# A change to a kernel

A Trainium2 kernel in raw Bass. Each change is traced through the code before it is run; then its result is given, and at the end why.

## The kernel

This version passes the check below. Parts that the changes do not touch are left out, as marked.

~~~python
from contextlib import ExitStack
import concourse.bass as bass
from concourse import mybir
F32 = mybir.dt.float32
F16 = mybir.dt.float16
I32 = mybir.dt.int32
U32 = mybir.dt.uint32
ALU = mybir.AluOpType
ACT = mybir.ActivationFunctionType
AX = mybir.AxisListType
ds = bass.ds
P = 128
LN_EPS = 1e-5
ATTN_EPS = 1e-6
W_SCALE = 256.0
A_SCALE = 16.0
UNSCALE = 1.0 / (W_SCALE * A_SCALE)
LAG = 4
def decoder_layer(nc, x, ctx_in, attn_w, wq_in, bq_in, wk_in, bk_in, wv_in, bv_in,
                  fc_s, bfc_s, proj_s, bproj_s, wr_in, fc, bfc, proj, bproj, out):
    B, S, D = x.shape
    CK = ctx_in.shape[1]
    E, _, H = fc.shape
    T = B * S
    TB = S // P
    TILES = T // P
    DK = D // P
    FC = H // P
    BLK = S
    NSH = T // BLK
    NRT = 2 * T // BLK + E - 1
    NBLK = NSH + NRT
    ROW = D + E + 1
    HALVES = 2 * (E + 1)
    SCALE = float(D) ** -0.5
    PADS = 3
    PAD_STEPS = NRT // PADS
    assert NRT % 4 == 3 and NRT % PADS == 0 and PAD_STEPS == B - 3
    assert S == 256 and D == 256 and H == 1024 and CK <= P
    rows_dram = nc.dram_tensor("rows_by_expert", [NRT * BLK, ROW], F32).ap()
    x2_dram = nc.dram_tensor("x2_residual", [T, D], F32).ap()
    def tiles_of(ap, b):
        return ap.rearrange("(b t p) n -> b p t n", t=TB, p=P)[ds(b, 1)].rearrange("b p t n -> p (b t) n")
    out_rows = out.rearrange("b s d -> (b s) d")
    x_rows = x.rearrange("b s d -> (b s) d")
    with ExitStack() as stack:
        def sb(name, shape, dt):
            return stack.enter_context(nc.sbuf_tensor(name, shape, dt))
        def pb(name, shape, dt=F32):
            return stack.enter_context(nc.psum_tensor(name, shape, dt))
        def sem(name):
            return stack.enter_context(nc.semaphore(name))
        w1 = sb("w1_parts", [P, HALVES * 2048], F16)
        w2 = sb("w2_parts", [P, HALVES * 2048], F16)
# ... lines 55 to 57 left out
        stage1 = sb("stage_w1", [P, 1024], F32)
        stage2 = sb("stage_w2", [P, 4, 256], F32)
# ... lines 60 to 80 left out
        max8 = sb("max8", [P, TB, 8], F32)
        max8_at = sb("max8_at", [P, TB, 8], U32)
        top = sb("top_values", [P, TILES, 2], F32)
        top_f = sb("top_experts", [P, TILES, 2], F32)
        dest = sb("dest_rows", [P, 2, TILES], I32)
        blk_expert = sb("block_expert", [P, NRT], I32)
        FW = ROW * TB + 512 + 1024 + 512 + 1024 + 512 + 256
        fbuf = sb("expert_buffers", [P, FW], F32)
        at = [0]
        def cut(n):
            at[0] += n
            return fbuf[:, at[0] - n:at[0]]
        xrow = cut(ROW * TB).rearrange("p (t w) -> p t w", t=TB)
        x2blk = cut(512).rearrange("p (t n) -> p t n", t=TB)
        xT = [cut(512).bitcast(F16).rearrange("p (k l n) -> p k l n", k=DK, l=2) for _ in range(2)]
        g32 = [cut(256) for _ in range(2)]
        gs = [cut(256).bitcast(F16).rearrange("p (l n) -> p l n", l=2) for _ in range(4)]
        ybuf = cut(512).rearrange("p (t n) -> p t n", t=TB)
        b2blk = cut(256)
        gate = [sb(f"gate{i}", [P, TB], F32) for i in range(2)]
        token = [sb(f"token{i}", [P, TB], I32) for i in range(2)]
        last = (HALVES - 6) * 2048
        tail1 = w1[:, last:last + 4 * 2048].bitcast(F32)
        tail2 = w2[:, last:last + 4 * 2048].bitcast(F32)
        regions = [[tail1, 0, 4096], [tail2, 0, 4096], [fbuf, 0, FW]]
        def lend(n, pattern=None, **dims):
            for r in regions:
                if r[2] - r[1] >= n:
                    r[1] += n
                    ap = r[0][:, r[1] - n:r[1]]
                    return ap.rearrange(pattern, **dims) if pattern else ap
            raise ValueError("no room")
# ... lines 113 to 135 left out
        flat_stage = [stage1[:, :], stage2[:, :, :].rearrange("p c n -> p (c n)")]
        route = [[tail2, 0, 4096]]
        def scratch(n):
            route[0][1] += n
            return tail2[:, route[0][1] - n:route[0][1]]
        TE = TILES * E
        def te(ap):
            return ap.rearrange("p (t e) -> p t e", e=E)
        hot = [te(scratch(TE)) for _ in range(2)]
# ... lines 145 to 188 left out
        ypair = [bank_kv, bank_st]
        rowT_ps = bank7[:, :].bitcast(F16)
        s = {}
        for name in ("proj_loaded proj_hi proj_lo const_loaded x_loaded ctx_loaded w1_loaded w2_loaded x2_stored pads_stored "
                     "ident16_set ones_set ident_set pow_set biasT_done bias_ready "
                     "sums_step stats_step var_ready rstd_ready xn1_ready xn2_ready xn3_ready "
                     "t1_done t2_done t3_done t1_copied t2_copied t1_split t2_split t3_copied "
                     "kv_done q_done expk_ready v_copied expq_ready reluk_ready reluq_ready kfeat_ready qfeat_ready "
                     "state_done state_copied attn_done z_step x1_ready "
                     "ctxT_done ctxT_copied k2v2_done k2_ready v2_ready q2_done q2_ready "
                     "scores_done smax_step smax_ready p_ready rinv_ready pT_done pT_copied pv_done x2_ready "
                     "logits_done logits_copied max_step top_step top_ready hi_step xf_ready w1_hi w2_hi w1_lo w2_lo "
                     "route_step route_iota last_w1_loaded last_w2_loaded last_hi last_lo exp_gate counts_done picked_ready routed rows_sent "
                     "up_done gelu_done g_hi g_ready down_done y_read y_ready rowT_done xT_ready "
                     "meta_taken carried xrow_loaded x2blk_loaded b2_loaded y_stored y_added").split():
            s[name] = sem(name)
        block = stack.enter_context(nc.Block())
        def live(b):
            return not isinstance(b, int) or 0 <= b < B
        def got(eng, name, b):
            eng.wait_ge(s[name], b + 1)
        def got_if(eng, name, b):
            if isinstance(b, int):
                b = min(b, B - 1)
                if b < 0:
                    return
            eng.wait_ge(s[name], b + 1)
        def apart(eng):
            eng.wait_ge(s["ones_set"], 1)
        def steps(eng, step, first, end):
            for i in range(-2, first):
                step(i)
            with eng.Fori(first, end) as i:
                step(i)
            for i in range(end, B + LAG + 1):
                step(i)
        def half_of(i):
            if isinstance(i, int) and not LAG <= i < B:
                return 2 * E + i if i in (0, 1) else None
            return i - LAG
        def part_count(i):
            if isinstance(i, int) and not LAG <= i < B:
                return min(max(i, 0), 2)
            return i - (LAG - 2)
        def stream(eng, body):
            body(0, 0, False, None)
            body(1, 1, False, "shared")
            with eng.Fori(1, NSH // 2 - 1) as j:
                for c in range(2):
                    body(2 * j + c, c, False, "shared")
            body(NSH - 2, 0, False, "shared")
            body(NSH - 1, 1, False, "shared")
            body(NSH, 0, True, "shared")
            body(NSH + 1, 1, True, "routed")
            with eng.Fori(0, (NRT - 3) // 4) as j:
                for c in range(4):
                    body(4 * j + (NSH + 2 + c), c % 2, True, "routed", at_start=c == 0)
            body(NBLK - 1, 0, True, "routed", at_start=True)
        def is_last(G):
            return isinstance(G, int) and G == NBLK - 1
        def next_kind(G, routed):
            if is_last(G):
                return None
            return "routed" if routed or (isinstance(G, int) and G == NSH - 1) else "shared"
        w1_half = fc.rearrange("e (k p) f -> (e k) p f", p=P)
        w2_half = proj.rearrange("e (h c p) n -> (e h) p c n", p=P, c=4)
        @block.sync
        def _(sp):
            def load(dst, src):
                sp.dma_start(dst, src).then_inc(s["const_loaded"], 16)
            sp.dma_start(rows[:, 0:TB, 0:D], tiles_of(x_rows, 0)).then_inc(s["x_loaded"], 16)
            for k in range(DK):
                rows_k = slice(k * P, (k + 1) * P)
                sp.dma_start(flat_stage[k][:, 0:3 * D], attn_w[rows_k, :]).then_inc(s["proj_loaded"], 16)
                sp.dma_start(flat_stage[k][:, 3 * D:4 * D], wq_in[rows_k, :]).then_inc(s["proj_loaded"], 16)
            load(wk, wk_in.rearrange("(k p) n -> p k n", p=P))
            load(wv, wv_in.rearrange("(k p) n -> p k n", p=P))
# ... lines 266 to 272 left out
            w2_shared = proj_s.rearrange("(h c p) n -> h p c n", p=P, c=4)
            def load_half(half, before):
                shared = isinstance(half, int) and half >= 2 * E
                a = w1_shared[half - 2 * E] if shared else w1_half[ds(half, 1)].rearrange("a p f -> p (a f)")
                c = w2_shared[half - 2 * E] if shared else w2_half[ds(half, 1)].rearrange("a p c n -> p (a c) n")
                sp.wait_ge(s["w1_lo"], before)
                sp.dma_start(stage1[:, :], a).then_inc(s["w1_loaded"], 16)
                sp.wait_ge(s["w2_lo"], before)
                sp.dma_start(stage2[:, :, :], c).then_inc(s["w2_loaded"], 16)
            def step(i):
                if isinstance(i, int) and i == 0:
# ... lines 284 to 293 left out
                if (isinstance(b, int) and 1 <= b < B) or not isinstance(b, int):
                    sp.wait_ge(s["x_loaded"], b * 16)
                    sp.dma_start(rows[:, ds(b * TB, TB), 0:D], tiles_of(x_rows, b)).then_inc(s["x_loaded"], 16)
                if live(i - 1):
                    b = i - 1
# ... lines 299 to 309 left out
            sp.wait_ge(s["logits_done"], B)
            sp.wait_ge(s["pads_stored"], PAD_STEPS * 16)
            def load_b2(G, e):
                sp.wait_ge(s["y_read"], G)
                src = bproj_s.rearrange("(a n) -> a n", a=1) if isinstance(e, int) else bproj[ds(e, 1)]
                sp.dma_start(b2blk, src.broadcast_to([P, D])).then_inc(s["b2_loaded"], 16)
            def finish_shared(G):
                got(sp, "y_ready", G)
                sp.dma_start(tiles_of(out_rows, G), ybuf).then_inc(s["y_stored"], 16)
            def shared_block(G):
                if isinstance(G, int) and G == 0:
                    sp.wait_ge(s["x2_stored"], B * 16)
                else:
                    sp.wait_ge(s["y_ready"], G)
                sp.dma_start(x2blk, tiles_of(x2_dram, G)).then_inc(s["x2blk_loaded"], 16)
                load_b2(G, E)
                if not (isinstance(G, int) and G == 0):
                    finish_shared(G - 1)
            for G in range(3):
                shared_block(G)
            sp.wait_ge(s["routed"], 1)
            load_half(2 * E - 4, HALVES - 4)
            with sp.Fori(1, NSH // 2 - 1) as j:
                for c in range(2):
                    shared_block(2 * j + (1 + c))
            sp.wait_ge(s["rows_sent"], 2 * TILES * 16)
            def load_rows(n):
                sp.wait_ge(s["meta_taken"], n)
                sp.dma_start(xrow, tiles_of(rows_dram, n)).then_inc(s["xrow_loaded"], 16)
            def expert_of(n):
                return sp.value_load(blk_expert[0:1, ds(n, 1)], min_val=0, max_val=E - 1)
            load_rows(0)
            shared_block(NSH - 1)
            load_rows(1)
            load_b2(NSH, expert_of(0))
            finish_shared(NSH - 1)
            with sp.Fori(1, NRT - 1) as n:
                load_rows(n + 1)
                load_b2(n + NSH, expert_of(n))
            load_b2(NRT - 1 + NSH, expert_of(NRT - 1))
        @block.gpsimd
        def _(pool):
# ... lines 352 to 356 left out
            pool.affine_select(out=ident[:, :], in_=ident[:, :], compare_op=ALU.not_equal, fill=1.0,
                               base=0, pattern=[[-1, P]], channel_multiplier=1).then_inc(s["ident_set"], 1)
            pool.memset(pad_row.bitcast(I32)[:, ROW - 1:ROW], T).then_inc(s["pow_set"], 1)
            pool.wait_ge(s["pow_set"], 3)
            pool.affine_select(out=earlier[:, :], in_=earlier[:, :], compare_op=ALU.is_gt, fill=0.0,
                               base=0, pattern=[[1, P]], channel_multiplier=-1).then_inc(s["ident_set"], 1)
            pool.wait_ge(s["ident_set"], 1)
            pool.tensor_copy(ident16[:, :], ident[:, :]).then_inc(s["ident16_set"], 1)
            def convert_lo(half, before):
                pool.wait_ge(s["w1_hi"], before + 1)
                pool.tensor_tensor(w1[:, ds(half * 2048 + 1024, 1024)], stage1[:, :], w1[:, ds(half * 2048, 1024)],
                                   ALU.subtract).then_inc(s["w1_lo"], 1)
            def step(i):
                if (half := half_of(i)) is not None:
                    convert_lo(half, part_count(i))
                if not isinstance(i, int) or i < B + LAG - 1:
                    pool.wait_ge(s["var_ready"], i + 3)
                    pool.tensor_tensor(rstd[:, :], var_eps[:, :], minus_half[:, :], ALU.pow)\
                        .then_inc(s["rstd_ready"], 1)
            steps(pool, step, LAG, B)
            pool.wait_ge(s["logits_done"], B)
            pool.wait_ge(s["xf_ready"], B)
            pool.iota(iota_i, [[0, TILES], [1, E]], base=0, channel_multiplier=0).then_inc(s["route_iota"], 1)
            pool.iota(iota_blk_i, [[1, NRT]], base=0, channel_multiplier=0).then_inc(s["route_iota"], 1)
            pool.memset(keep, 1.0).then_inc(s["route_iota"], 1)
            pool.memset(ones_e, 1.0)
            pool.wait_ge(s["route_iota"], 3)
            pool.memset(keep[:, :, 0:1], 0.0).then_inc(s["route_iota"], 1)
            pool.iota(rows_i[:, :, ROW - 1], [[P, TILES]], base=0, channel_multiplier=1)\
                .then_inc(s["route_iota"], 1)
            pool.wait_ge(s["route_iota"], 5)
            pool.wait_ge(s["routed"], 1)
            pool.wait_ge(s["pads_stored"], PAD_STEPS * 16)
            for t in range(TILES):
                for j in range(2):
                    pool.indirect_dma_start(
                        out=rows_dram, out_offset=bass.IndirectOffsetOnAxis(ap=dest[:, j, t:t + 1].bitcast(U32), axis=0),
                        in_=rows[:, t, :], in_offset=None).then_inc(s["rows_sent"], 16)
            staged = ((w1, stage1[:, :], w1_half, stage1[:, :], "w1_loaded"),
                      (w2, flat_stage[1], w2_half, stage2[:, :, :], "w2_loaded"))
            for q in range(4):
                half = 2 * E - 4 + q
                for k, (w, stage, weights, dst, loaded) in enumerate(staged):
                    hi = w[:, half * 2048:half * 2048 + 1024]
                    lo = w[:, half * 2048 + 1024:half * 2048 + 2048]
                    if q == 0:
                        pool.wait_ge(s[loaded], (HALVES - 3) * 16)
                    else:
                        pool.wait_ge(s["last_" + loaded], q * 16)
                    pool.tensor_scalar(stage, stage, W_SCALE, None, ALU.mult).then_inc(s["last_hi"], 1)
                    pool.wait_ge(s["last_hi"], 4 * q + 2 * k + 1)
                    pool.tensor_copy(hi, stage).then_inc(s["last_hi"], 1)
                    pool.wait_ge(s["last_hi"], 4 * q + 2 * k + 2)
                    pool.tensor_tensor(lo, stage, hi, ALU.subtract).then_inc(s["last_lo"], 1)
                    if q < 3:
                        pool.wait_ge(s["last_lo"], 2 * q + k + 1)
                        pool.dma_start(dst, weights[half + 1]).then_inc(s["last_" + loaded], 16)
            last_token = pool.to_reg(T - 1)
            def add_block(n, parity):
                pool.wait_ge(s["y_ready"], n + (NSH + 1))
                pool.wait_ge(s["carried"], n)
                if isinstance(n, int) and n == 0:
                    pool.wait_ge(s["y_stored"], NSH * 16)
                else:
                    pool.wait_ge(s["y_added"], n * (16 * TB))
                pool.tensor_tensor(carrier[:, :], minus_half[:, 0:1], minus_half[:, 0:1], ALU.add)\
                    .then_inc(s["carried"], 1)
                for t in range(TB):
                    pool.indirect_dma_start(
                        out=out_rows, out_offset=bass.IndirectOffsetOnAxis(ap=token[parity][:, t:t + 1].bitcast(U32), axis=0),
                        in_=ybuf[:, t, :], in_offset=None, bounds_check=last_token, oob_is_err=False,
                        compute_op=ALU.add).then_inc(s["y_added"], 16)
            add_block(0, 0)
            with pool.Fori(0, (NRT - 1) // 2) as j:
                for c in range(2):
                    add_block(2 * j + (1 + c), (1 + c) % 2)
            pool.wait_ge(s["y_added"], NRT * TB * 16)
        @block.scalar
        def _(act):
            def copy(dst, src, name):
                act.activation(dst, src, ACT.Copy).then_inc(s[name], 1)
            def convert_w1(half, before):
                act.wait_ge(s["w1_loaded"], (before + 1) * 16)
                act.activation(w1[:, ds(half * 2048, 1024)], stage1[:, :], ACT.Copy, scale=W_SCALE)
                act.activation(stage1[:, :], stage1[:, :], ACT.Copy, scale=W_SCALE).then_inc(s["w1_hi"], 1)
            def convert_w2(half, before):
                act.wait_ge(s["w2_loaded"], (before + 1) * 16)
                act.activation(w2[:, ds(half * 2048, 1024)], flat_stage[1], ACT.Copy, scale=W_SCALE)\
                    .then_inc(s["w2_hi"], 1)
            def step(i):
                if live(i):
                    got(act, "t1_done", i)
                    act.activation(xnT[0][:, :, 0, :], tr, ACT.Copy, scale=A_SCALE).then_inc(s["t1_copied"], 1)
                if live(i - 1):
                    got(act, "state_done", i - 1)
# ... lines 452 to 464 left out
                if live(i):
                    got(act, "kv_done", i)
                    got_if(act, "kfeat_ready", i - 1)
                    act.activation(expk, bank_kv[:, :, 0:D], ACT.Exp, scale=UNSCALE).then_inc(s["expk_ready"], 1)
                    got_if(act, "state_done", i - 1)
                    act.activation(kfeat, bank_kv[:, :, 0:D], ACT.Relu, scale=UNSCALE).then_inc(s["reluk_ready"], 1)
                    act.activation(vones[:, :, 0:D], bank_kv[:, :, D:2 * D], ACT.Copy, scale=UNSCALE)\
                        .then_inc(s["v_copied"], 1)
                    got(act, "q_done", i)
                    got_if(act, "qfeat_ready", i - 1)
                    act.activation(expq, qps, ACT.Exp, scale=UNSCALE).then_inc(s["expq_ready"], 1)
                if live(i - 3):
                    got(act, "pT_done", i - 3)
                    got_if(act, "pv_done", i - 4)
                    copy(probT[0:CK, :], pT_ps[0:CK, :], "pT_copied")
                if live(i - 2):
                    got(act, "t2_done", i - 2)
                    act.activation(xnT[1][:, :, 0, :], tr, ACT.Copy, scale=A_SCALE).then_inc(s["t2_copied"], 1)
                if live(i):
                    got_if(act, "attn_done", i - 1)
                    act.activation(qfeatT, qps, ACT.Relu, scale=UNSCALE).then_inc(s["reluq_ready"], 1)
                if live(i - 2):
                    got(act, "ctxT_done", i - 2)
# ... lines 488 to 509 left out
            for k in range(DK):
                op = act.activation(proj16[:, k, 0, :], flat_stage[k], ACT.Copy, scale=W_SCALE)
            op.then_inc(s["proj_hi"], 1)
            steps(act, step, LAG + 1, B)
            act.wait_ge(s["route_step"], 1)
            act.activation(edlog, dlog, ACT.Exp).then_inc(s["exp_gate"], 1)
            def body(G, parity, routed, before, at_start=False):
                e = E
                if routed:
                    e = act.value_load(blk_expert[0:1, ds(G - NSH, 1)], min_val=0, max_val=E - 1)
                for f in range(FC):
                    got(act, "up_done", FC * G + f)
                    if not (isinstance(G, int) and FC * G + f < 2):
                        act.wait_ge(s["g_ready"], FC * G + (f - 1))
                    bias = bias_cols[:, ds(e * FC + f, 1)]
                    act.activation(g32[f % 2], hid[f % 2][:, 0:BLK], ACT.Gelu_apprx_tanh, bias=bias,
                                   scale=UNSCALE).then_inc(s["gelu_done"], 1)
                    if f == 5 and not is_last(G):
                        got(act, "rowT_done", G + 1)
                        copy(xT[1 - parity].rearrange("p k l n -> p (k l n)"), rowT_ps, "xT_ready")
            act.wait_ge(s["logits_done"], B)
            stream(act, body)
        @block.vector
        def _(dve):
            route_count = [0]
            def chain(op, name, count, own=False):
                op.then_inc(s[name], 1)
                if own:
                    apart(dve)
                dve.wait_ge(s[name], count)
            def layer_norm(n, b):
                got_if(dve, f"t{n + 1}_done", b - 1)
                if n == 2:
                    got_if(dve, "xf_ready", b - 1)
                for t in range(TB):
                    r = rows[:, ds(b * TB + t, 1), 0:D].rearrange("p a n -> p (a n)")
                    op = dve.tensor_scalar(xn[n][:, t, :], r, mv[:, n, t, 0:1],
                                           rstd[:, n * TB + t:n * TB + t + 1], ALU.subtract, ALU.mult)
                op.then_inc(s[f"xn{n + 1}_ready"], 1)
            def split_lo(n):
                dve.scalar_tensor_tensor(xnT[n][:, :, 1, :], tr, A_SCALE, xnT[n][:, :, 0, :], ALU.mult, ALU.subtract)\
                    .then_inc(s[f"t{n + 1}_split"], 1)
            def step(i):
# ... lines 553 to 569 left out
                if live(i - 3):
# ... lines 571 to 573 left out
                    chain(dve.reduce_max(nmax[:, :], sc_ps, AX.X, negate=True), "smax_step", b + 1)
                    dve.tensor_scalar(nbias[:, :], nmax[:, :], SCALE, None, ALU.mult).then_inc(s["smax_ready"], 1)
                if live(i - 4):
                    b = i - 4
# ... lines 578 to 657 left out
            def then(op):
                route_count[0] += 1
                chain(op, "route_step", route_count[0])
            def over_e(ap):
                return ap.rearrange("p (t a) -> p t a", a=1).broadcast_to([P, TILES, E])
# ... lines 663 to 672 left out
            def route(part):
                if part == 0:
                    dve.wait_ge(s["exp_gate"], 1)
                    then(dve.tensor_scalar(gden, edlog, 1.0, None, ALU.add))
                    then(dve.reciprocal(g1, gden))
                elif part == 1:
                    then(dve.tensor_tensor(g2, g1, edlog, ALU.mult))
                    dve.tensor_tensor(gated, hot[0], over_e(g1), ALU.mult)
                elif part == 2:
                    then(dve.tensor_tensor(chosen, hot[1], over_e(g2), ALU.mult))
                    then(dve.tensor_tensor(rows[:, :, D:D + E], gated, chosen, ALU.add))
                elif part == 3:
                    dve.wait_ge(s["counts_done"], 1)
                    then(dve.tensor_copy(totals, count_ps[:, 1, :].rearrange("p (t e) -> p e t", e=E)))
                elif part == 4:
                    then(dve.tensor_tensor_scan(upto.rearrange("p e t -> p (e t)"), keep.rearrange("p e t -> p (e t)"),
                                                totals.rearrange("p e t -> p (e t)"), 0.0, ALU.mult, ALU.add))
                elif part == 5:
                    then(dve.tensor_scalar(nblk_i, upto[:, :, TILES - 1], float(BLK - 1), None, ALU.add))
                    then(dve.tensor_scalar(nblk_i2, nblk_i, BLK.bit_length() - 1, None, ALU.logical_shift_right))
                    then(dve.tensor_copy(nblk, nblk_i2))
                elif part == 6:
                    then(dve.tensor_tensor_scan(blk_end, ones_e, nblk, 0.0, ALU.mult, ALU.add))
                    then(dve.tensor_tensor(first_row, blk_end, nblk, ALU.subtract))
                elif part == 7:
                    dve.tensor_tensor(base, upto, totals, ALU.subtract)
                elif part == 8:
                    then(dve.tensor_tensor(past, iota_blk.rearrange("p (n a) -> p n a", a=1).broadcast_to([P, NRT, E]),
                                           blk_end.rearrange("p (a e) -> p a e", a=1).broadcast_to([P, NRT, E]),
                                           ALU.is_ge))
                elif part == 9:
                    then(dve.tensor_reduce(blk_f, past, AX.X, ALU.add))
                    dve.tensor_scalar(blk_expert[:, :], blk_f, float(E - 1), None, ALU.min)
                elif part == 10:
                    then(dve.scalar_tensor_tensor(
                        base, first_row.rearrange("p (e a) -> p e a", a=1).broadcast_to([P, E, TILES]), float(BLK),
                        base, ALU.mult, ALU.add))
                elif part == 11:
                    then(dve.tensor_tensor(place, te(count_ps[:, 0, :]), base.rearrange("p e t -> p t e"), ALU.add))
                elif part < 16:
                    j = (part - 12) // 2
                    if part % 2 == 0:
                        then(dve.tensor_tensor(chosen, place, hot[j], ALU.mult))
                    else:
                        then(dve.tensor_reduce(dest_f[:, j, :], chosen, AX.X, ALU.add))
                    if part == 15:
                        dve.tensor_copy(dest[:, :, :], dest_f).then_inc(s["routed"], 1)
            def evacuate(G, parity, shared):
                dve.wait_ge(s["down_done"], FC * (G + 1))
                dve.wait_ge(s["b2_loaded"], 16 * (G + 1))
                if not (isinstance(G, int) and G == 0):
                    if shared or (isinstance(G, int) and G == NSH):
                        dve.wait_ge(s["y_stored"], 16 * G)
                    else:
                        dve.wait_ge(s["y_added"], (16 * TB) * (G - NSH))
                for t in range(TB):
                    op = dve.scalar_tensor_tensor(ybuf[:, t, :], ypair[parity][:, t, 0:D], UNSCALE, b2blk,
                                                  ALU.mult, ALU.add)
                op.then_inc(s["y_read"], 1)
                dve.wait_ge(s["y_read"], G + 1)
                if shared:
                    dve.wait_ge(s["x2blk_loaded"], 16 * (G + 1))
                    dve.tensor_tensor(ybuf, ybuf, x2blk, ALU.add).then_inc(s["y_ready"], 1)
                else:
                    for t in range(TB):
                        op = dve.tensor_scalar(ybuf[:, t, :], ybuf[:, t, :], gate[parity][:, t:t + 1], None, ALU.mult)
                    op.then_inc(s["y_ready"], 1)
            def body(G, parity, routed, before, at_start=False):
                for f in range(FC):
                    c = FC * G + f
                    got(dve, "gelu_done", c)
                    if not (isinstance(c, int) and c < 4):
                        dve.wait_ge(s["down_done"], c - 3)
                    g = gs[f % 4]
                    chain(dve.tensor_scalar(g[:, 0, :], g32[f % 2], A_SCALE, None, ALU.mult), "g_hi", c + 1)
                    dve.scalar_tensor_tensor(g[:, 1, :], g32[f % 2], A_SCALE, g[:, 0, :], ALU.mult, ALU.subtract)\
                        .then_inc(s["g_ready"], 1)
                    if isinstance(G, int) and G < 2:
                        route(FC * G + f)
                    if f == 2 and not (isinstance(G, int) and G == 0):
                        evacuate(G - 1, 1 - parity, shared=before == "shared")
                    if f == 6 and next_kind(G, routed) == "routed":
                        n = G + (1 - NSH)
                        expert = dve.value_load(blk_expert[0:1, ds(n, 1)], min_val=0, max_val=E - 1)
                        got(dve, "rowT_done", G + 1)
                        if not (isinstance(n, int) and n < 2):
                            dve.wait_ge(s["y_added"], (n - 1) * (16 * TB))
                        dve.tensor_copy(gate[1 - parity][:, :],
                                        xrow[:, :, ds(expert + D, 1)].rearrange("p t a -> p (t a)"))
                        dve.tensor_copy(token[1 - parity][:, :], xrow[:, :, ROW - 1].bitcast(I32))\
                            .then_inc(s["meta_taken"], 1)
            dve.wait_ge(s["xf_ready"], B)
            stream(dve, body)
            evacuate(NBLK - 1, 0, shared=False)
        @block.tensor
        def _(pe):
            def tile(t):
                return slice(t * P, (t + 1) * P)
            def transpose_norm(n):
                for t in range(TB):
                    for k in range(DK):
                        op = pe.transpose(tr[:, k, tile(t)], xn[n][:, t, tile(k)], ident[:, :])
                return op
            PASSES = ((0, 0), (0, 1), (1, 0))
            def project_q(dst, first, x):
                for m in range(DK):
                    for k in range(DK):
                        for a, c in PASSES:
                            op = pe.matmul(dst[:, m, :], proj16[:, k, c, first + m * P:first + (m + 1) * P],
                                           x[:, k, a, :], start=(k, a, c) == (0, 0, 0), stop=(k, a, c) == (DK - 1, 1, 0))
                return op
            def transpose_rows(source):
                for k in range(DK):
                    for part in range(2):
                        for t in range(TB):
                            at = ((k * 2 + part) * TB + t) * P
                            op = pe.transpose(rowT_ps[:, at:at + P], source(t, part, k), ident16[:, :])
                op.then_inc(s["rowT_done"], 1)
            def shared_source(G):
                def source(t, part, k):
                    at = part * D + k * P
                    return rows16[:, ds(G * TB + t, 1), at:at + P].rearrange("p a n -> p (a n)")
                return source
# ... lines 796 to 905 left out
            def routed_source(t, part, k):
                at = part * D + k * P
                return xrow16[:, t, at:at + P]
            def up(G, parity, e, f):
                c = FC * G + f
                if not (isinstance(c, int) and c < 2):
                    pe.wait_ge(s["gelu_done"], c - 1)
                x = xT[parity]
                for k in range(DK):
                    w_hi, w_lo = (w1[:, ds(e * 4096 + (k * 2048 + part * 1024 + f * P), P)] for part in range(2))
                    pe.matmul(hid[f % 2][:, 0:BLK], w_hi, x[:, k, 0, :], start=k == 0, stop=False)
                    pe.matmul(hid[f % 2][:, 0:BLK], w_hi, x[:, k, 1, :], start=False, stop=False)
                    op = pe.matmul(hid[f % 2][:, 0:BLK], w_lo, x[:, k, 0, :], start=False, stop=k == DK - 1)
                op.then_inc(s["up_done"], 1)
            def down(G, parity, e, f):
                c = FC * G + f
                got(pe, "g_ready", c)
# ... lines 923 to 927 left out
                    y = ypair[parity][:, t, 0:D]
                    pe.matmul(y, g[:, 0, tile(t)], w_hi, start=f == 0, stop=False)
                    pe.matmul(y, g[:, 0, tile(t)], w_lo, start=False, stop=False)
                    op = pe.matmul(y, g[:, 1, tile(t)], w_hi, start=False, stop=f == FC - 1)
                op.then_inc(s["down_done"], 1)
            held = [E]
            def body(G, parity, routed, before, at_start=False):
                def expert_of(n):
                    return pe.value_load(blk_expert[0:1, ds(n, 1)], min_val=0, max_val=E - 1)
                if isinstance(G, int) and G == NSH:
                    pe.wait_ge(s["routed"], 1)
                    pe.wait_ge(s["last_lo"], 8)
                e = expert_of(G - NSH) if routed else E
                if before != "routed":
                    e_before = E
                else:
                    e_before = expert_of(G - (NSH + 1)) if at_start else held[0]
                held[0] = e
                for f in range(FC):
                    if f == 0:
                        got(pe, "xT_ready", G)
                    up(G, parity, e, f)
                    if f >= 2:
                        down(G, parity, e, f - 2)
                    elif before is not None:
                        down(G - 1, 1 - parity, e_before, FC - 2 + f)
                    if f == 1 and isinstance(G, int) and G == 0:
                        pe.wait_ge(s["x2_ready"], B)
                        pe.wait_ge(s["logits_copied"], B)
                        pe.wait_ge(s["xf_ready"], B)
                        pe.wait_ge(s["ident_set"], 2)
                        pe.wait_ge(s["ones_set"], 1)
                        pe.wait_ge(s["picked_ready"], 1)
                        pe.matmul(count_ps[:, 0, :], earlier[:, :], picked, start=True, stop=True)
                        pe.matmul(count_ps[:, 1, :], ones16[:, :], picked, start=True, stop=True)\
                            .then_inc(s["counts_done"], 1)
                    if f == 4 and not is_last(G):
                        if next_kind(G, routed) == "routed":
                            pe.wait_ge(s["xrow_loaded"], 16 * (G + (2 - NSH)))
                            transpose_rows(routed_source)
                        else:
                            transpose_rows(shared_source(G + 1))
                if is_last(G):
                    for f in range(FC - 2, FC):
                        down(G, parity, e, f)
            pe.wait_ge(s["w1_lo"], HALVES - 4)
            pe.wait_ge(s["w2_lo"], HALVES - 4)
            stream(pe, body)
_INS = ['x', 'ctx_1024', 'L0_attn_W', 'L0_xattn_Wq', 'L0_xattn_bq', 'L0_xattn_Wk', 'L0_xattn_bk', 'L0_xattn_Wv',
        'L0_xattn_bv', 'L0_ffn_Wfc_s', 'L0_ffn_bfc_s', 'L0_ffn_Wproj_s', 'L0_ffn_bproj_s', 'L0_ffn_Wr',
        'L0_ffn_Wfc', 'L0_ffn_bfc', 'L0_ffn_Wproj', 'L0_ffn_bproj']
def kernel(**inputs):
# ... lines 980 to 984 left out
    for name in _INS:
        a = np.ascontiguousarray(inputs[name])
        arrays["in_" + name] = a
        args.append(nc.dram_tensor("in_" + name, a.shape, mybir.dt.from_np(a.dtype), kind="ExternalInput").ap())
    out = nc.dram_tensor("out", inputs["x"].shape, F32, kind="ExternalOutput").ap()
# ... lines 990 to 993 left out
~~~

## The check

Each version is built for the chip and then run in the instruction-level simulator with its race detector on. The run must end, and the outputs must be finite and agree with the reference within bounds. A version can fail by a data race, a semaphore race, a deadlock, NaN or inf, wrong values, a read of memory that it has not written, or a refusal by the build. The simulator fills memory that was never written with NaN and refuses most reads of bytes that still belong to an earlier tile. The race detector takes semaphore waits and drains, with what follows from them, as order. Queue order serves between TensorE's matmuls and transposes, except in the row-tile case below; on another engine it does not order a compute instruction's write after an earlier compute instruction's read, whatever the distance. It also counts as data races, when nothing orders them, two engines on one PSUM bank and 32-partition quadrant, reads included; two matmuls from different row tiles of one tiling mode into one bank and quadrant; and two Pool instructions in which different Q7 cores both read or both write the same 16 partitions, the cores being counted from each operand's start partition. A wait on an engine's compute instruction covers its earlier compute instructions. Most reads of SBUF or PSUM bytes last written under another tensor's name are refused, padding included.

## Change 1, to the kernel above

~~~diff
--- before.py
+++ after.py
@@ -16,6 +16,9 @@
 A_SCALE = 16.0
 UNSCALE = 1.0 / (W_SCALE * A_SCALE)
 LAG = 4
+SLOTS = 4
+LAST = 4
+CONVERT_FROM = 3
 def decoder_layer(nc, x, ctx_in, attn_w, wq_in, bq_in, wk_in, bk_in, wv_in, bv_in,
                   fc_s, bfc_s, proj_s, bproj_s, wr_in, fc, bfc, proj, bproj, out):
     B, S, D = x.shape
@@ -33,6 +36,9 @@
     ROW = D + E + 1
     HALVES = 2 * (E + 1)
     SCALE = float(D) ** -0.5
+    CONVERT_END = 8
+    LOOPS = (NRT - 4) // SLOTS
+    assert CONVERT_FROM + LAST < CONVERT_END < NSH - 2 and CONVERT_END % 2 == 0
     PADS = 3
     PAD_STEPS = NRT // PADS
     assert NRT % 4 == 3 and NRT % PADS == 0 and PAD_STEPS == B - 3
@@ -84,7 +90,7 @@
         top_f = sb("top_experts", [P, TILES, 2], F32)
         dest = sb("dest_rows", [P, 2, TILES], I32)
         blk_expert = sb("block_expert", [P, NRT], I32)
-        FW = ROW * TB + 512 + 1024 + 512 + 1024 + 512 + 256
+        FW = ROW * TB + 512 + 1024 + 512 + 1024 + 1024 + 256
         fbuf = sb("expert_buffers", [P, FW], F32)
         at = [0]
         def cut(n):
@@ -95,10 +101,10 @@
         xT = [cut(512).bitcast(F16).rearrange("p (k l n) -> p k l n", k=DK, l=2) for _ in range(2)]
         g32 = [cut(256) for _ in range(2)]
         gs = [cut(256).bitcast(F16).rearrange("p (l n) -> p l n", l=2) for _ in range(4)]
-        ybuf = cut(512).rearrange("p (t n) -> p t n", t=TB)
+        ybuf = [cut(512).rearrange("p (t n) -> p t n", t=TB) for _ in range(2)]
         b2blk = cut(256)
         gate = [sb(f"gate{i}", [P, TB], F32) for i in range(2)]
-        token = [sb(f"token{i}", [P, TB], I32) for i in range(2)]
+        token = [sb(f"token{i}", [P, TB], I32) for i in range(SLOTS)]
         last = (HALVES - 6) * 2048
         tail1 = w1[:, last:last + 4 * 2048].bitcast(F32)
         tail2 = w2[:, last:last + 4 * 2048].bitcast(F32)
@@ -198,9 +204,9 @@
                      "ctxT_done ctxT_copied k2v2_done k2_ready v2_ready q2_done q2_ready "
                      "scores_done smax_step smax_ready p_ready rinv_ready pT_done pT_copied pv_done x2_ready "
                      "logits_done logits_copied max_step top_step top_ready hi_step xf_ready w1_hi w2_hi w1_lo w2_lo "
-                     "route_step route_iota last_w1_loaded last_w2_loaded last_hi last_lo exp_gate counts_done picked_ready routed rows_sent "
+                     "route_step route_iota exp_gate counts_done picked_ready routed rows_sent "
                      "up_done gelu_done g_hi g_ready down_done y_read y_ready rowT_done xT_ready "
-                     "meta_taken carried xrow_loaded x2blk_loaded b2_loaded y_stored y_added").split():
+                     "meta_taken carried xrow_loaded x2blk_loaded b2_loaded y_stored0 y_stored1 y_added").split():
             s[name] = sem(name)
         block = stack.enter_context(nc.Block())
         def live(b):
@@ -232,18 +238,21 @@
             return i - (LAG - 2)
         def stream(eng, body):
             body(0, 0, False, None)
-            body(1, 1, False, "shared")
-            with eng.Fori(1, NSH // 2 - 1) as j:
+            for G in range(1, CONVERT_END):
+                body(G, G % 2, False, "shared")
+            with eng.Fori(CONVERT_END // 2, NSH // 2 - 1) as j:
                 for c in range(2):
-                    body(2 * j + c, c, False, "shared")
+                    body(2 * j + c, c, False, "shared", prior=j + (c - 1))
             body(NSH - 2, 0, False, "shared")
             body(NSH - 1, 1, False, "shared")
-            body(NSH, 0, True, "shared")
-            body(NSH + 1, 1, True, "routed")
-            with eng.Fori(0, (NRT - 3) // 4) as j:
-                for c in range(4):
-                    body(4 * j + (NSH + 2 + c), c % 2, True, "routed", at_start=c == 0)
-            body(NBLK - 1, 0, True, "routed", at_start=True)
+            body(NSH, 0, True, "shared", slot=0)
+            for n in range(1, 3):
+                body(NSH + n, n % 2, True, "routed", slot=n)
+            with eng.Fori(0, LOOPS) as j:
+                for c in range(SLOTS):
+                    body(SLOTS * j + (NSH + 3 + c), (3 + c) % 2, True, "routed", at_start=c == 0, slot=(3 + c) % SLOTS)
+            for n in range(3 + LOOPS * SLOTS, NRT):
+                body(NSH + n, n % 2, True, "routed", at_start=n == 3 + LOOPS * SLOTS, slot=n % SLOTS)
         def is_last(G):
             return isinstance(G, int) and G == NBLK - 1
         def next_kind(G, routed):
@@ -313,10 +322,10 @@
                 sp.wait_ge(s["y_read"], G)
                 src = bproj_s.rearrange("(a n) -> a n", a=1) if isinstance(e, int) else bproj[ds(e, 1)]
                 sp.dma_start(b2blk, src.broadcast_to([P, D])).then_inc(s["b2_loaded"], 16)
-            def finish_shared(G):
+            def finish_shared(G, parity):
                 got(sp, "y_ready", G)
-                sp.dma_start(tiles_of(out_rows, G), ybuf).then_inc(s["y_stored"], 16)
-            def shared_block(G):
+                sp.dma_start(tiles_of(out_rows, G), ybuf[parity]).then_inc(s[f"y_stored{parity}"], 16)
+            def shared_block(G, parity):
                 if isinstance(G, int) and G == 0:
                     sp.wait_ge(s["x2_stored"], B * 16)
                 else:
@@ -324,14 +333,16 @@
                 sp.dma_start(x2blk, tiles_of(x2_dram, G)).then_inc(s["x2blk_loaded"], 16)
                 load_b2(G, E)
                 if not (isinstance(G, int) and G == 0):
-                    finish_shared(G - 1)
-            for G in range(3):
-                shared_block(G)
+                    finish_shared(G - 1, 1 - parity)
+            for G in range(CONVERT_FROM):
+                shared_block(G, G % 2)
             sp.wait_ge(s["routed"], 1)
-            load_half(2 * E - 4, HALVES - 4)
-            with sp.Fori(1, NSH // 2 - 1) as j:
+            for q in range(LAST):
+                load_half(2 * E - LAST + q, HALVES - LAST + q)
+                shared_block(CONVERT_FROM + q, (CONVERT_FROM + q) % 2)
+            with sp.Fori((CONVERT_FROM + LAST - 1) // 2, NSH // 2 - 1) as j:
                 for c in range(2):
-                    shared_block(2 * j + (1 + c))
+                    shared_block(2 * j + (1 + c), (1 + c) % 2)
             sp.wait_ge(s["rows_sent"], 2 * TILES * 16)
             def load_rows(n):
                 sp.wait_ge(s["meta_taken"], n)
@@ -339,10 +350,10 @@
             def expert_of(n):
                 return sp.value_load(blk_expert[0:1, ds(n, 1)], min_val=0, max_val=E - 1)
             load_rows(0)
-            shared_block(NSH - 1)
+            shared_block(NSH - 1, (NSH - 1) % 2)
             load_rows(1)
             load_b2(NSH, expert_of(0))
-            finish_shared(NSH - 1)
+            finish_shared(NSH - 1, (NSH - 1) % 2)
             with sp.Fori(1, NRT - 1) as n:
                 load_rows(n + 1)
                 load_b2(n + NSH, expert_of(n))
@@ -392,44 +403,28 @@
                     pool.indirect_dma_start(
                         out=rows_dram, out_offset=bass.IndirectOffsetOnAxis(ap=dest[:, j, t:t + 1].bitcast(U32), axis=0),
                         in_=rows[:, t, :], in_offset=None).then_inc(s["rows_sent"], 16)
-            staged = ((w1, stage1[:, :], w1_half, stage1[:, :], "w1_loaded"),
-                      (w2, flat_stage[1], w2_half, stage2[:, :, :], "w2_loaded"))
-            for q in range(4):
-                half = 2 * E - 4 + q
-                for k, (w, stage, weights, dst, loaded) in enumerate(staged):
-                    hi = w[:, half * 2048:half * 2048 + 1024]
-                    lo = w[:, half * 2048 + 1024:half * 2048 + 2048]
-                    if q == 0:
-                        pool.wait_ge(s[loaded], (HALVES - 3) * 16)
-                    else:
-                        pool.wait_ge(s["last_" + loaded], q * 16)
-                    pool.tensor_scalar(stage, stage, W_SCALE, None, ALU.mult).then_inc(s["last_hi"], 1)
-                    pool.wait_ge(s["last_hi"], 4 * q + 2 * k + 1)
-                    pool.tensor_copy(hi, stage).then_inc(s["last_hi"], 1)
-                    pool.wait_ge(s["last_hi"], 4 * q + 2 * k + 2)
-                    pool.tensor_tensor(lo, stage, hi, ALU.subtract).then_inc(s["last_lo"], 1)
-                    if q < 3:
-                        pool.wait_ge(s["last_lo"], 2 * q + k + 1)
-                        pool.dma_start(dst, weights[half + 1]).then_inc(s["last_" + loaded], 16)
             last_token = pool.to_reg(T - 1)
-            def add_block(n, parity):
+            def add_block(n, slot):
                 pool.wait_ge(s["y_ready"], n + (NSH + 1))
                 pool.wait_ge(s["carried"], n)
                 if isinstance(n, int) and n == 0:
-                    pool.wait_ge(s["y_stored"], NSH * 16)
+                    for parity in range(2):
+                        pool.wait_ge(s[f"y_stored{parity}"], NSH // 2 * 16)
                 else:
                     pool.wait_ge(s["y_added"], n * (16 * TB))
                 pool.tensor_tensor(carrier[:, :], minus_half[:, 0:1], minus_half[:, 0:1], ALU.add)\
                     .then_inc(s["carried"], 1)
                 for t in range(TB):
                     pool.indirect_dma_start(
-                        out=out_rows, out_offset=bass.IndirectOffsetOnAxis(ap=token[parity][:, t:t + 1].bitcast(U32), axis=0),
-                        in_=ybuf[:, t, :], in_offset=None, bounds_check=last_token, oob_is_err=False,
+                        out=out_rows, out_offset=bass.IndirectOffsetOnAxis(ap=token[slot][:, t:t + 1].bitcast(U32), axis=0),
+                        in_=ybuf[slot % 2][:, t, :], in_offset=None, bounds_check=last_token, oob_is_err=False,
                         compute_op=ALU.add).then_inc(s["y_added"], 16)
             add_block(0, 0)
-            with pool.Fori(0, (NRT - 1) // 2) as j:
-                for c in range(2):
-                    add_block(2 * j + (1 + c), (1 + c) % 2)
+            with pool.Fori(0, (NRT - 3) // SLOTS) as j:
+                for c in range(SLOTS):
+                    add_block(SLOTS * j + (1 + c), (1 + c) % SLOTS)
+            for n in range(NRT - 2, NRT):
+                add_block(n, n % SLOTS)
             pool.wait_ge(s["y_added"], NRT * TB * 16)
         @block.scalar
         def _(act):
@@ -513,7 +508,10 @@
             steps(act, step, LAG + 1, B)
             act.wait_ge(s["route_step"], 1)
             act.activation(edlog, dlog, ACT.Exp).then_inc(s["exp_gate"], 1)
-            def body(G, parity, routed, before, at_start=False):
+            def convert_last(half, w, stage, loaded, done):
+                act.wait_ge(s[loaded], (HALVES - 2 * E + half + 1) * 16)
+                act.activation(w[:, half * 2048:half * 2048 + 1024], stage, ACT.Copy, scale=W_SCALE).then_inc(s[done], 1)
+            def body(G, parity, routed, before, at_start=False, slot=0, prior=None):
                 e = E
                 if routed:
                     e = act.value_load(blk_expert[0:1, ds(G - NSH, 1)], min_val=0, max_val=E - 1)
@@ -527,6 +525,12 @@
                     if f == 5 and not is_last(G):
                         got(act, "rowT_done", G + 1)
                         copy(xT[1 - parity].rearrange("p k l n -> p (k l n)"), rowT_ps, "xT_ready")
+                    if isinstance(G, int) and 0 <= G - CONVERT_FROM < LAST:
+                        half = 2 * E - LAST + G - CONVERT_FROM
+                        if f == 1:
+                            convert_last(half, w1, stage1[:, :], "w1_loaded", "w1_hi")
+                        elif f == 3:
+                            convert_last(half, w2, flat_stage[1], "w2_loaded", "w2_hi")
             act.wait_ge(s["logits_done"], B)
             stream(act, body)
         @block.vector
@@ -717,27 +721,37 @@
                         then(dve.tensor_reduce(dest_f[:, j, :], chosen, AX.X, ALU.add))
                     if part == 15:
                         dve.tensor_copy(dest[:, :, :], dest_f).then_inc(s["routed"], 1)
-            def evacuate(G, parity, shared):
+            def evacuate(G, parity, shared, prior=None):
                 dve.wait_ge(s["down_done"], FC * (G + 1))
                 dve.wait_ge(s["b2_loaded"], 16 * (G + 1))
                 if not (isinstance(G, int) and G == 0):
-                    if shared or (isinstance(G, int) and G == NSH):
-                        dve.wait_ge(s["y_stored"], 16 * G)
+                    if isinstance(G, int) and G in (NSH, NSH + 1):
+                        dve.wait_ge(s[f"y_stored{parity}"], 16 * (NSH // 2))
+                    elif shared:
+                        if not (isinstance(G, int) and G < 2):
+                            dve.wait_ge(s[f"y_stored{parity}"], 16 * prior)
                     else:
-                        dve.wait_ge(s["y_added"], (16 * TB) * (G - NSH))
+                        dve.wait_ge(s["y_added"], (16 * TB) * (G - (NSH + 1)))
                 for t in range(TB):
-                    op = dve.scalar_tensor_tensor(ybuf[:, t, :], ypair[parity][:, t, 0:D], UNSCALE, b2blk,
+                    op = dve.scalar_tensor_tensor(ybuf[parity][:, t, :], ypair[parity][:, t, 0:D], UNSCALE, b2blk,
                                                   ALU.mult, ALU.add)
                 op.then_inc(s["y_read"], 1)
                 dve.wait_ge(s["y_read"], G + 1)
                 if shared:
                     dve.wait_ge(s["x2blk_loaded"], 16 * (G + 1))
-                    dve.tensor_tensor(ybuf, ybuf, x2blk, ALU.add).then_inc(s["y_ready"], 1)
+                    dve.tensor_tensor(ybuf[parity], ybuf[parity], x2blk, ALU.add).then_inc(s["y_ready"], 1)
                 else:
                     for t in range(TB):
-                        op = dve.tensor_scalar(ybuf[:, t, :], ybuf[:, t, :], gate[parity][:, t:t + 1], None, ALU.mult)
+                        op = dve.tensor_scalar(ybuf[parity][:, t, :], ybuf[parity][:, t, :], gate[parity][:, t:t + 1], None, ALU.mult)
                     op.then_inc(s["y_ready"], 1)
-            def body(G, parity, routed, before, at_start=False):
+            def split_last(half, w, stage, ready, done, chunk):
+                dve.wait_ge(s[ready], HALVES - 2 * E + half + 1)
+                cols = slice(chunk * 512, chunk * 512 + 512)
+                op = dve.scalar_tensor_tensor(w[:, half * 2048 + 1024:half * 2048 + 2048][:, cols], stage[:, cols], W_SCALE,
+                                              w[:, half * 2048:half * 2048 + 1024][:, cols], ALU.mult, ALU.subtract)
+                if chunk == 1:
+                    op.then_inc(s[done], 1)
+            def body(G, parity, routed, before, at_start=False, slot=-1, prior=None):
                 for f in range(FC):
                     c = FC * G + f
                     got(dve, "gelu_done", c)
@@ -750,16 +764,22 @@
                     if isinstance(G, int) and G < 2:
                         route(FC * G + f)
                     if f == 2 and not (isinstance(G, int) and G == 0):
-                        evacuate(G - 1, 1 - parity, shared=before == "shared")
+                        evacuate(G - 1, 1 - parity, shared=before == "shared", prior=(G - 1) // 2 if isinstance(G, int) else prior)
+                    if isinstance(G, int) and 0 <= G - CONVERT_FROM < LAST:
+                        half = 2 * E - LAST + G - CONVERT_FROM
+                        if f in (4, 5):
+                            split_last(half, w1, stage1[:, :], "w1_hi", "w1_lo", f - 4)
+                        elif f in (6, 7):
+                            split_last(half, w2, flat_stage[1], "w2_hi", "w2_lo", f - 6)
                     if f == 6 and next_kind(G, routed) == "routed":
                         n = G + (1 - NSH)
                         expert = dve.value_load(blk_expert[0:1, ds(n, 1)], min_val=0, max_val=E - 1)
                         got(dve, "rowT_done", G + 1)
-                        if not (isinstance(n, int) and n < 2):
-                            dve.wait_ge(s["y_added"], (n - 1) * (16 * TB))
+                        if not (isinstance(n, int) and n < SLOTS):
+                            dve.wait_ge(s["y_added"], (n - (SLOTS - 1)) * (16 * TB))
                         dve.tensor_copy(gate[1 - parity][:, :],
                                         xrow[:, :, ds(expert + D, 1)].rearrange("p t a -> p (t a)"))
-                        dve.tensor_copy(token[1 - parity][:, :], xrow[:, :, ROW - 1].bitcast(I32))\
+                        dve.tensor_copy(token[(slot + 1) % SLOTS][:, :], xrow[:, :, ROW - 1].bitcast(I32))\
                             .then_inc(s["meta_taken"], 1)
             dve.wait_ge(s["xf_ready"], B)
             stream(dve, body)
@@ -931,12 +951,13 @@
                     op = pe.matmul(y, g[:, 1, tile(t)], w_hi, start=False, stop=f == FC - 1)
                 op.then_inc(s["down_done"], 1)
             held = [E]
-            def body(G, parity, routed, before, at_start=False):
+            def body(G, parity, routed, before, at_start=False, slot=0, prior=None):
                 def expert_of(n):
                     return pe.value_load(blk_expert[0:1, ds(n, 1)], min_val=0, max_val=E - 1)
                 if isinstance(G, int) and G == NSH:
                     pe.wait_ge(s["routed"], 1)
-                    pe.wait_ge(s["last_lo"], 8)
+                    pe.wait_ge(s["w1_lo"], HALVES)
+                    pe.wait_ge(s["w2_lo"], HALVES)
                 e = expert_of(G - NSH) if routed else E
                 if before != "routed":
                     e_before = E
~~~

### Trace

1. The hunks in order.
- Constants `SLOTS`, `LAST`, `CONVERT_FROM`, `CONVERT_END`, `LOOPS`.
- `FW` grows by 512 floats; `ybuf` becomes two buffers, so `b2blk` moves; `token` becomes four tensors.
- Semaphores: the four `last_*` go, and `y_stored` splits by parity.
- `stream`: shared blocks 1 to 7 unrolled, routed blocks re-split, `slot` and `prior` added.
- SP: `finish_shared`/`shared_block` take a parity; four `load_half` calls are interleaved.
- Pool: the conversion of the last four halves is removed; `add_block` takes a slot.
- ACT: `convert_last` for blocks 3 to 6. DVE: `split_last`, new waits in `evacuate`, token wait at distance `SLOTS`.
- PE: waits on `w1_lo` and `w2_lo` at `HALVES`.

2. Numbers. The asserts `NRT // PADS == B - 3` and `NRT = 2 * T // BLK + E - 1` give B = E + 8. E is not printed; E = 8 is used here: B = NSH = 16, NRT = 39, NBLK = 55, HALVES = 18, LOOPS = 35 // 4 = 8. The new assert reads 7 < 8 < 14, with 8 even.

3. Does `stream` visit each block once? Shared: 0, 1..7, then `Fori(4, 7)` gives 8..13, then 14, 15. Routed: 0, 1, 2, then n = 4j + 3 + c for j = 0..7, which is 3..34, then 35..38. The loop slot is (3 + c) % 4 = n % 4 and the parity is n % 2. `at_start` is true at the first loop body and at n = 35, so PE reloads the preceding expert where `held` would be stale. Block 54 has parity 0, as `evacuate(NBLK - 1, 0, ...)` expects. The three `body` functions all accept the new keywords.

4. Space. `fbuf` grows by 2048 bytes and tokens by 16. The weights take 147456, the stages 8192, `fbuf` 4882 * 4 = 19528; `rows`, from its uses, takes 32 * 265 * 4 = 33920. That is 209096, against roughly 208 KiB = 212992 by the Trainium skill's SBUF page. Allocations in lines 55-57 and 60-80 are left out, so the total cannot be formed. This remains a real residual risk, with no printed line showing an overflow.

5. Can the moved `b2blk` or `ybuf[1]` hit lent scratch? `lend` fills `fbuf` from the front, and growing `FW` does not move a request that already fitted. The new `b2blk` lies past the old end. `ybuf[1]` starts where the old `b2blk` started; that region was already overwritten by DMA at block 0. Its first write is in `evacuate(1)`, after `down_done`, `gelu_done` and `b2_loaded`, the latter behind SP's `logits_done`, `pads_stored` and `x2_stored` waits. Ordered.

6. `ybuf` reuse in the shared phase. `evacuate(G - 1, ..., prior=(G - 1) // 2)` waits `16 * prior` on the buffer's parity. Block 2: y_stored0 >= 16, the store of block 0. Block 3: y_stored1 >= 16, the store of block 1. In the loop, j = 5, c = 0 evacuates block 9 with prior 4: stores 1, 3, 5, 7. With c = 1, block 10 has prior 5: stores 0..8 even. Block 15 has prior 7, stores 1..13. Each count covers exactly the previous user of that buffer.

7. Can two stores in flight fill one count? The Trainium skill's DMA page warns that intermediate counts mislead when in-flight DMAs share a semaphore. The store of G + 2 needs `y_ready` for G + 2, whose evacuation waited for the store of G in full. Each parity semaphore therefore has at most one store in flight.

8. Transition. Block 16 waits y_stored0 >= 128, eight even stores; block 17 waits y_stored1 >= 128, which includes block 15. Routed n >= 2 waits y_added >= 32 * (n - 1), so the add of n - 2 has landed. Pool waits `n * (16 * TB)` before issuing add n, so later adds cannot fill the count. `add_block(0, 0)` waits 128 on both parities before touching `out`, covering every shared store.

9. Tokens and gates. For n = 3 the body has slot 2 and writes `token[3]` without a wait, its first use. For n = 4, y_added >= 32, so add 0 has finished reading `token[0]`. For n = 38 the wait is 35 * 32 and add 34 was the last user of slot 2. Block 15 on DVE uses the default `slot=-1`, giving `token[0]` for n = 0. Pool's `Fori(0, 9)` gives n = 1..36, then 37, 38; slots are n % 4, and `slot % 2` matches the DVE parity. A gate is overwritten at f == 6, after its reader at f == 2, with DVE's own `g_hi` waits between.

10. Last halves. The steps load 16, 17 and 0..11, 14 in all. SP at q = 0 calls `load_half(12, 14)`. ACT waits `w1_loaded` at (18 - 16 + 12 + 1) * 16 = 240, the fifteenth load. DVE waits `w1_hi` >= 15, writes two chunks of 512, and increments on chunk 1, making `w1_lo` 15, what q = 1 waits for. q = 3 ends at 18, PE's new wait at block 16. Pool's first 14 increments of `w1_lo` precede DVE's, since SP's load waited for 14. The `w2_lo` increments before this are in omitted lines; the old `load_half` needed 14 too.

11. Are values the same? The old path scaled stage by 256, copied, subtracted. The new one scales in `activation` and computes `stage * W_SCALE - hi` in one DVE instruction; multiplying by a power of two is exact in ordinary range. Both inputs are SBUF tensors from partition 0, so the skill's quadrant hazard is not met.

12. Who still uses the tail of w1 and w2? Halves 12..15 hold `tail1`/`tail2`, with routing scratch. SP waits `routed` before the load; ACT writes only after that load. `routed` follows DVE's last route instruction, which followed PE's `counts_done` and ACT's `exp_gate`; each wait covers earlier instructions. Pool's later indirect DMAs read `rows` and `dest`, named tensors. `minus_half` was read after the old conversion too, which had already overwritten those halves, so it likely lies outside them. PE meanwhile reads expert 8, halves 16 and 17. Routed weights are read only past both waits at 18.

13. Stage reuse: the second load waits for DVE's `w1_lo`, and DVE had waited for ACT's `w1_hi`, so both readers are finished. `stage2` follows the same chain on `w2_lo`.

14. Is there a cycle among SP, ACT and DVE? SP finishes `shared_block(2)` once y_ready is 2, at DVE body 2, f = 2; then it loads half 12. ACT in body 3 needs only that load. SP's `shared_block(3)` needs y_ready 3, from DVE body 3, f = 2, before any split. SP then waits w1_lo 15 (body 3, f = 5) and w2_lo 15 (f = 7). ACT in body 4 needs loads depending only on body 3. `evacuate(3)` in body 4 needs b2 and x2blk from `shared_block(3)`, already issued. The same holds through body 6. SP's loop `Fori(3, 7)` then gives 7..14, followed by 15.

15. At the boundary: `evacuate(16)` needs y_stored0 128, from `finish_shared(14)` inside `shared_block(15)`; `evacuate(17)` needs `finish_shared(15)`, whose y_ready 16 comes in body 16. `load_rows(1)` needs meta_taken 1, in body 15 at f = 6. SP advances without waiting on a later block.

16. Weighing. No printed line yields a fault. The riskiest new access is ACT's write into the `tail` halves during block 3, ordered by `sp.wait_ge(s["routed"], 1)` ahead of `load_half`. The alternative is an SBUF refusal from unseen allocations in step 4. The forecast is a pass.

Verdict before the run: it passes the check (chance of passing: 86 in 100).

### Result

The version passed the check. It also gave the right result on a Trainium2 chip.

## Why change 1 passed

A near version read memory that it had not written, or went out of bounds:

~~~text
RuntimeError: Attempt to read data for sbuf tensor token1 (id: 39) accessed memory that's uninitialized
~~~

From that version to this one:

~~~diff
--- before.py
+++ after.py
@@ -246,5 +246,5 @@
             body(NSH - 2, 0, False, "shared")
             body(NSH - 1, 1, False, "shared")
-            body(NSH, 0, True, "shared")
+            body(NSH, 0, True, "shared", slot=0)
             for n in range(1, 3):
                 body(NSH + n, n % 2, True, "routed", slot=n)
~~~

The place that the near version breaks is the handover from shared to routed blocks. At `f == 6`, DVE writes the metadata of the next block to `token[(slot + 1) % SLOTS]`. DVE's `body` defaults to `slot=-1`, which suits block `NSH - 1`: it writes `token[0]` for n = 0. Block `NSH` must pass `slot=0`, so that n = 1 goes to `token[1]`, which Pool reads in `add_block(1, 1)`, the first trip of its loop.

The near version omits `slot=0` there. By the code, block `NSH` then falls back to -1 and writes `token[0]` again. Blocks `NSH + 1` and `NSH + 2` write `token[2]` and `token[3]`, and the next write of slot 1 belongs to n = 5. DVE cannot get there first: that write waits for `y_added` of 2 * 32, which includes add 1. The message names `token1` as uninitialized, which matches.

The deciding rule comes from the code: producer and consumer must both use n % `SLOTS`. The message shows that the checker refuses the unwritten read. In the passing version `slot=0`, the slots 1 and 2 from `slot=n`, `(3 + c) % SLOTS` in the loop and `n % SLOTS` after it keep the two sides equal. The wait `(n - (SLOTS - 1)) * (16 * TB)` protects reuse.

The trace in hindsight. The forecast was right. Step 9 decided the token rotation: it matched Pool's slots to n % 4 and noticed the default `slot=-1` at block 15. On the DVE side it worked out n = 3, 4, 38 and 0 but never n = 1, where `slot=0` is essential; step 3 did not trace that argument either. Steps 6 to 8 closed the `ybuf` stores, and steps 10 to 15 the moved conversion. The SBUF total in step 4 and the scratch placement in steps 5 and 12 rested partly on left-out lines; the pass settles that the build has room. E = 8 was an assumed value.

To carry over. When a buffer rotation gets a slot argument with a default, compute the written and read slot for each peeled call around a phase change, especially the second use, where a default right for the first call gives the wrong slot.
